# A change to a kernel

A Trainium2 kernel in raw Bass. Each change is traced through the code before it is run; then its result is given, and at the end why.

## The inputs

From the reference program:

~~~python
kernel_name = 'mk_seq_preln_d1_jaxref_r4_b1bb38'
~~~

The reference program's inputs, by name, type and shape:

~~~text
L0_attn_q_x: float32 [4, 2048, 256]
L0_attn_ln1_w: float32 [256]
L0_attn_ln1_b: float32 [256]
L0_attn_wq: float32 [256, 256]
L0_attn_bq: float32 [256]
L0_attn_wk: float32 [256, 256]
L0_attn_bk: float32 [256]
L0_attn_wv: float32 [256, 256]
L0_attn_bv: float32 [256]
L0_attn_wo: float32 [256, 256]
L0_attn_bo: float32 [256]
L0_attn_ln2_w: float32 [256]
L0_attn_ln2_b: float32 [256]
L0_attn_fc_w: float32 [256, 1024]
L0_attn_fc_b: float32 [1024]
L0_attn_proj_w: float32 [1024, 256]
L0_attn_proj_b: float32 [256]
L0_ffn_gate_w: float32 [8, 256]
L0_ffn_gate_b: float32 [8]
L0_ffn_expert_w: float32 [8, 256, 256]
L0_ffn_expert_b: float32 [8, 256]
~~~

## The kernel

This version passes the check below. Parts that the changes do not touch are left out, as marked.

~~~python
import numpy as np
from contextlib import ExitStack
import concourse.bass as bass
from concourse import mybir
BATCH, SEQ, D = 4, 2048, 256
H, HD = 16, 16
MLP = 4 * D
E = 8
TOP = 2
P = 128
NC = D // P
NM = MLP // P
T = 512
SUB = T // P
TILES = BATCH * SEQ // T
PER_BATCH = SEQ // T
RING = 4
XRING = 4
X2RING = 1
SLOTS = 4
NQ = 4
QT = T // NQ
HALF = QT // 2
TB = 4
TA = 2 * TB
GG = QT // TA
RG = 4
HG = GG // 2
ROUNDS = GG // RG
K_PARTS, Q_PARTS = (0, 1, 0), (0, 0, 1)
KP = HD * len(K_PARTS)
TERMS = tuple(zip(K_PARTS, Q_PARTS))
EPS = 1e-5
DEN_EPS = 1e-6
LAG = {"L": 0, "DS": 0, "D1": 0, "X": 0, "D2": 0, "K0": 1, "K1": 1, "VL": 1, "VT": 1, "B0": 1, "B9": 1, "Y": 2, "N": 2, "A2": 2, "R": 2, "YB": 2, "SA": 2, "N0": 2,
       "H": 2, "J7": 3, "JA": 3, "XS": 4, "J2": 4, "Z": 4, "E": 4, "F1": 7, "F3": 7, "F4": 7, "FX": 7, "XL": 7, "F2": 7}
FULL = ["L", "XS", "M1", "VL", "K0", "J2", "Y", "M2", "DS", "M3", "Z", "D1", "M4", "N0", "XL", "X", "J7", "JA", "YB", "E", "VT", "N", "D2", "K1", "A2",
        "F1", "R", "F3", "B0", "F4", "SA", "H", "FX", "B9", "F2"]
HEAD = ["L", "XS", "M1", "VL", "K0", "J2", "Y", "M2", "DS", "M3", "Z", "D1", "M4", "N0", "XL", "E", "X", "J7", "JA", "YB", "G", "VT", "N", "D2", "K1", "A2",
        "F1", "R", "F3", "B0", "F4", "SA", "H", "FX", "B9", "F2"]
def of_round(r):
    return "BC" if r[0] == "M" else r[0], int(r[1]) - 1
def rounds(name):
    out = {}
    for r in range(ROUNDS):
        c, b = {
            "pq_full0": (1, 0), "pq_free0": (1, 0), "pq_full1": (1, 0), "pq_free1": (1, 0), "rest_ready": (2, 0),
            "pt_free0": (0, r % 2 == 0), "pt_free1": (0, r % 2 == 1), "am_used": (0, 1),
            "ps_full0": (0, 2 * (r < ROUNDS - 1)), "ps_free0": (0, 2 * (r < ROUNDS - 1)),
            "ps_full1": (0, 2 * (r < ROUNDS - 1)), "ps_free1": (0, 2 * (r < ROUNDS - 1)),
            "nd_out": (0, 16 * (r % 2)), "num_in0": (0, 48 * (r == 1)), "num_in1": (0, 48 * (r == ROUNDS - 1)),
        }[name]
        out.update({f"B{r + 1}": int(b), f"C{r + 1}": c, f"M{r + 1}": int(b) + c})
    return out
INC = {
    "pt_full0": {"W1": 1, "WS": 1, "X": 1, "D2": 1, "VT": 1, "H": 1, "G": 1},
    "pt_free0": {"W1": 1, "WS": 1, "X": 1, "D2": 1, "VT": 1, "H": 1, "G": 1, **rounds("pt_free0")},
    "pt_full1": {"X": 1, "D2": 1, "VT": 1, "H": 1},
    "pt_free1": {"X": 1, "D2": 1, "VT": 1, "H": 1, **rounds("pt_free1")},
    "pq_full0": {"D2": 1, "F1": 1, "F3": 1, **rounds("pq_full0")},
    "pq_free0": {"D2": 1, "F1": 1, "F3": 1, **rounds("pq_free0")},
    "pq_full1": {"D2": 1, "F1": 1, "F3": 1, **rounds("pq_full1")},
    "pq_free1": {"D2": 1, "F1": 1, "F3": 1, **rounds("pq_free1")},
    "am_used": rounds("am_used"),
    "ps_full0": {"B0": 1, "B9": 1, "D2": 1, "A2": 1, "E": 1, **rounds("ps_full0")},
    "ps_free0": {"B0": 1, "B9": 1, "D2": 1, "A2": 1, "E": 1, **rounds("ps_free0")},
    "ps_full1": {"B0": 1, "B9": 1, "D2": 1, "A2": 1, "E": 1, **rounds("ps_full1")},
    "ps_free1": {"B0": 1, "B9": 1, "D2": 1, "A2": 1, "E": 1, **rounds("ps_free1")},
    "pj_full0": {"J7": 1, "F2": 1}, "pj_free0": {"JA": 1, "F2": 1}, "pj_full1": {"J7": 1, "F2": 1}, "pj_free1": {"JA": 1, "F2": 1},
    "x_in": {"L": 16},
    "x2_out": {"XS": 16}, "x2_in": {"XL": 16},
    "var_ready": {"DS": 1, "A2": 1}, "rstd_ready": {"DS": 1, "A2": 1},
    "varz_ready": {"J2": 1}, "rstdz_ready": {"J2": 1},
    "xhat_ready": {"D1": 1},
    "f_ready": {"D2": 2 * NC}, "hi_ready": {"D2": 2 * NC}, "lo_ready": {"D2": 2 * NC},
    "q_out": {"D2": 32}, "k_out": {"D2": 32}, "v_out": {"D2": 16},
    "kq_in0": {"K0": 192}, "kq_in1": {"K1": 192}, "v_in": {"VL": 32 * NQ},
    "nd_out": rounds("nd_out"), "num_in0": rounds("num_in0"), "num_in1": rounds("num_in1"),
    "attnT_ready": {"N": 1},
    "y_ready": {"Y": 1}, "yb_ready": {"YB": 1}, "s_ready": {"P": 1, "SA": 1},
    "h_ready": {"R": 1}, "rest_ready": rounds("rest_ready"), "h_round": {"H": NC},
    "z_ready": {"Z": 1},
    "pool_ready": {"G": 1}, "logit_ready": {"G": 1}, "gexp_ready": {"G": 1}, "gate_ready": {"G": 1},
    "acc_ready": {"P": 1, "F1": 2, "F4": 2},
    "out_stored": {"P": 16, "F2": 16},
    "dve_chain": {"N0": 2, "N": 3, "DS": 2, "A2": 2, "J2": 2, "G": 13},
    "xw_in": {"P": 16, "FX": 32 * E}, "x_mm": {"P": 1, "FX": 2 * E}, "x_ge": {"P": 1, "FX": 2 * E},
    "x_sum": {"P": 1, "FX": 2 * E},
    "choice_ready": {"G": 1}, "chosen_in": {"P": 16, "G": 64},
    "pool_chain": {"YB": 1},
}
class Place:
    def __init__(self, stage, i, base, rates):
        self.stage, self.i, self.base, self.rates = stage, i, base, rates
        self.t = i - LAG[stage] if stage in LAG else None
    def at(self, name, more=0):
        value = self.base.get(name, 0) + more
        for index, rate in self.rates:
            if rate.get(name, 0):
                value = index * rate[name] + value
        return value
def total(stages):
    out = {}
    for name, by in INC.items():
        out[name] = sum(by.get(s, 0) for s in stages)
    return out
def plus(a, b, times=1):
    return {k: a.get(k, 0) + times * b.get(k, 0) for k in INC}
def walk(eng, run):
    base = total(["P"])
    def stages(names, i, rates):
        nonlocal base
        for s in names:
            run(Place(s, i, base, rates))
            base = plus(base, total([s]))
    def loop(lo, hi, names):
        nonlocal base
        rate = total(names)
        at = base
        with eng.Fori(0, hi - lo) as k:
            stages(names, k + lo, [(k, rate)])
        base = plus(at, rate, hi - lo)
    first = ["L", "DS", "D1", "X", "D2"]
    second = ["K0", "K1", "VL", "VT", "B0", "B9"]
    late = ["XS", "J2", "Z", "E"]
    last = ["XL", "F1", "F3", "F4", "FX", "F2"]
    def without(names, *out):
        return [s for s in names if s not in out]
    stages(["DS"], 0, [])
    stages(["L"], 1, [])
    stages(["D1", "W1", "X", "D2"], 0, [])
    stages(["DS", "D1", "VL", "K0", "K1", "X", "D2", "WS", "VT", "B0", "B9"], 1, [])
    stages([s.replace("M", "B") for s in without(FULL, "J7", "JA", *late, *last)], 2, [])
    stages(without(FULL, *late, *last), 3, [])
    loop(4, 7, without(FULL, *last))
    at, rate, head = base, total(FULL), total(HEAD)
    epoch = plus(head, rate, PER_BATCH - 1)
    with eng.Fori(0, 2) as e:
        stages(HEAD, e * PER_BATCH + 7, [(e, epoch)])
        with eng.Fori(0, PER_BATCH - 1) as k:
            stages(FULL, e * PER_BATCH + k + 8, [(e, epoch), (k, rate)])
    base = plus(at, epoch, 2)
    stages(HEAD, 15, [])
    stages(without(FULL, *first), 16, [])
    stages(without(FULL, *first, *second), 17, [])
    stages(["XS", "C1", "J2", "C2", "Z", "C3", "C4", "XL", "J7", "JA", "E", "F1", "F3", "F4", "FX", "F2"], 18, [])
    stages(["XS", "J2", "Z", "XL", "E", "G", "F1", "F3", "F4", "FX", "F2"], 19, [])
    loop(20, 23, last)
def build(nc, x, wqkv, wo, fcw, pjw, gw, ew, eb, cols, rows, ident_d, mask_d, out):
    f32 = mybir.dt.float32
    f32r = mybir.dt.float32r
    ALU = mybir.AluOpType
    ACT = mybir.ActivationFunctionType
    AX = mybir.AxisListType.X
    ctx = ExitStack()
    with ctx:
        def sb(name, shape, dt=f32):
            return ctx.enter_context(nc.sbuf_tensor(name, shape, dt))
        def sem(name):
            return ctx.enter_context(nc.semaphore(name))
        w_qkv = sb("w_qkv", [P, 3, NC, D])
        w_o = sb("w_o", [P, 2, NC, D], f32r)
        w_fc = sb("w_fc", [P, 2, NC, MLP], f32r)
        w_pj = sb("w_pj", [P, 2, NM, D], f32r)
        w_g = sb("w_g", [P, NC, E])
        w_e = sb("w_e", [P, TOP, NC, D])
        b_e = sb("b_e", [P, TOP + 1, NC])
        NCOL = 4 * NC + 3 * NC + NM
        col = sb("col", [P, NCOL])
        ln1w, ln1b, ln2w, ln2b = (col[:, NC * n:NC * (n + 1)] for n in range(4))
        b_qkv = col[:, 8:8 + 3 * NC]
        b_fc = col[:, 8 + 3 * NC:8 + 3 * NC + NM]
# ... lines 173 to 227 left out
        choice_i = ctx.enter_context(nc.sbuf_tensor("choice_i", [P, 4], mybir.dt.int32))
        pt = [ctx.enter_context(nc.psum_tensor(f"pt{n}", [P, 512], f32)) for n in range(2)]
        pq = [ctx.enter_context(nc.psum_tensor(f"pq{n}", [P, 512], f32)) for n in range(2)]
        ps = [ctx.enter_context(nc.psum_tensor(f"ps{n}", [P, 512], f32)) for n in range(2)]
        pj = [ctx.enter_context(nc.psum_tensor(f"pj{n}", [P, 512], f32)) for n in range(2)]
        qk_dram = [nc.dram_tensor(f"scratch_{n}", (2, 2, 2 * NQ, D, HALF), f32, kind="Internal").ap() for n in "qk"]
        x2_dram = nc.dram_tensor("scratch_x2", (TILES, P, SUB, D), f32, kind="Internal").ap()
        v_dram = nc.dram_tensor("scratch_v", (D, T), f32, kind="Internal").ap()
        nd_dram = nc.dram_tensor("scratch_nd", (NQ, 2 * HD, H, QT), f32, kind="Internal").ap()
        S = {name: sem(name) for name in INC}
# ... lines 238 to 246 left out
        def waiter(eng, own=False):
            def wait(name, value):
                if not isinstance(value, int) or value > 0:
                    eng.wait_ge(S[name], value)
                    if own and not isinstance(value, int):
                        eng.sem_inc(held, 1)
            return wait
        def qk_bank(j):
            return (ps[j], f"ps_full{j}") if j < NC else (pt[j - NC], f"pt_full{j - NC}")
        def more_chosen(eng):
            return eng.value_load(choice_i[0:1, TOP:TOP + 1], min_val=0, max_val=1)
        @block.sync
        def _(sp):
# ... lines 260 to 267 left out
            def run(p):
                at = p.at
                if p.stage == "L":
                    for u in range(2):
                        wait(f"pj_free{u}", at(f"pj_free{u}"))
                    sp.dma_start(x_sb[:, p.t % XRING], x_t[p.t]).then_inc(S["x_in"], 16)
                if p.stage == "XS":
                    for u in range(2):
                        wait(f"pj_free{u}", at(f"pj_free{u}"))
                    sp.dma_start(x2_dram[p.t], x2_sb[:, p.t % X2RING]).then_inc(S["x2_out"], 16)
                if p.stage == "XL":
                    wait("x2_out", at("x2_out"))
                    wait("out_stored", at("out_stored"))
                    sp.dma_start(out_sb[:, :, :], x2_dram[p.t]).then_inc(S["x2_in"], 16)
                if p.stage == "D2":
                    for n, c in enumerate("qk"):
                        for m in range(NC):
                            wait("lo_ready", at("lo_ready", NC * n + m + 1))
                            sp.dma_start(qk_dram[n][p.t % 2].rearrange("w u (c p) t -> c p (w u) t", p=P)[m],
                                         hidden[:, NC * n + m].bitcast(f32).rearrange("p w (u t) -> p (w u) t", t=HALF)
                                         ).then_inc(S[f"{c}_out"], 16)
                if p.stage == "VL":
                    wait("v_out", at("v_out"))
                    for u in range(2):
                        wait(f"pt_full{u}", at(f"pt_full{u}"))
                    if isinstance(p.t, int) and p.t == 0:
                        sp.wait_ge(const_done, 4)
                    src = v_dram.rearrange("(h d) (j b t) -> j b d h t", d=HD, j=NQ, b=2)
                    for j in range(NQ):
                        for b in range(2):
                            sp.dma_start(vd[2 * j + b::2 * NQ].rearrange("p (h t) -> p h t", h=H), src[j, b]).then_inc(S["v_in"], 16)
                if p.stage in ("K0", "K1"):
                    for b in range(2):
                        wait(f"ps_full{b}", at(f"ps_full{b}"))
# ... lines 302 to 304 left out
                    for n, dst, parts in ((0, qd, Q_PARTS), (1, kd, K_PARTS)):
                        src = qk_dram[n][p.t % 2].rearrange("w (f g b) (d h) t -> w f b d g (h t)", f=2, g=2, h=H)
                        for f in range(2):
                            for r, w in enumerate(parts):
                                lo = 64 * f + r
                                sp.dma_start(dst[lo:lo + KP:len(parts), half].bitcast(f32).rearrange("p (g x) -> p g x", g=2),
                                             src[w, f, half]).then_inc(S[f"kq_in{half}"], 16)
                if p.stage in ("B2", "M2", "B4", "M4"):
                    half = int(p.stage[1]) // 2 - 1
                    part = slice(HALF * half, HALF * (half + 1))
                    wait("pt_free0", at("pt_free0"))
                    wait("pt_free1", at("pt_free1", 1))
                    sp.dma_start(nd_dram.rearrange("j e h t -> (j e) h t")[:, :, part], ot[:, :, part]).then_inc(S["nd_out"], 16)
                    wait("attnT_ready", at("attnT_ready"))
                    wait("nd_out", at("nd_out", 16))
                    for c, dst in ((0, num[:, 0]), (1, num[:, 1]), (2, den)):
                        src = nd_dram[:, P // H * c:P // H * (c + 1)].rearrange("j e h t -> (e h) j t")
                        sp.dma_start(dst.rearrange("p (j t) -> p j t", j=NQ)[:, :, part], src[:, :, part]).then_inc(S[f"num_in{half}"], 16)
                if p.stage == "FX":
                    wait("choice_ready", at("choice_ready"))
                    more = more_chosen(sp)
                    with sp.If(more > 0):
                        with sp.Fori(0, E) as e:
                            sp.wait_ge(S["x_sum"], at("x_sum", 2 * e))
                            sp.sem_inc(held, 1)
                            sp.dma_start(w_x, ew[:, e]).then_inc(S["xw_in"], 16)
                            sp.dma_start(b_e[:, TOP], eb[:, e]).then_inc(S["xw_in"], 16)
                    with sp.Else():
                        sp.sem_inc(S["xw_in"], 32 * E)
                if p.stage == "F2":
                    for u in range(2):
                        wait(f"pj_free{u}", at(f"pj_free{u}", 1))
                    sp.dma_start(out_t[p.t], out_sb[:, :, :]).then_inc(S["out_stored"], 16)
            walk(sp, run)
            sp.wait_ge(S["out_stored"], 16 * (TILES + 1))
        @block.gpsimd
        def _(pool):
            wait = waiter(pool)
            nc.gpsimd.memset(mhalf[:, :], -0.5).then_inc(const_done, 1)
            nc.gpsimd.memset(vd[:, :], 0.0).then_inc(const_done, 1)
            nc.gpsimd.memset(vb[:, :, :], 1.0).then_inc(const_done, 1)
            nc.gpsimd.memset(held_act[:, :], 0.0).then_inc(const_done, 1)
            nc.gpsimd.memset(zero[:, :], 0.0).then_inc(const_done, 1)
            for j in range(NQ):
                nc.gpsimd.memset(den_eps[32 * j:32 * (j + 1)], DEN_EPS).then_inc(const_done, 1)
                pool.wait_ge(const_done, 6 + 2 * j)
                nc.gpsimd.memset(den_eps[32 * j:32 * j + HD], 0.0).then_inc(const_done, 1)
            pool.wait_ge(const_done, 5 + 2 * NQ)
            pool.wait_ge(w_in[3], 16)
            pool.sem_inc(S["s_ready"], 1)
            pool.sem_inc(S["acc_ready"], 1)
            pool.sem_inc(S["out_stored"], 16)
            for name in ("x_mm", "x_ge", "x_sum"):
                pool.sem_inc(S[name], 1)
            pool.sem_inc(S["xw_in"], 16)
            pool.sem_inc(S["chosen_in"], 16)
            def rows_of(lo):
                return row[:, lo:lo + D].unsqueeze(1).broadcast_to([P, SUB, D])
            def run(p):
                at = p.at
                if p.stage == "DS":
                    wait("var_ready", at("var_ready", 1))
                    nc.gpsimd.tensor_tensor(rs1[:, p.t % RING], var2[:, :, :],
                                            mhalf[:, :].rearrange("p (a s) -> p a s", a=2), ALU.pow).then_inc(S["rstd_ready"], 1)
                if p.stage == "YB":
                    wait("y_ready", at("y_ready"))
                    for u in range(2):
                        wait(f"pj_free{u}", at(f"pj_free{u}"))
                    nc.gpsimd.tensor_tensor(x1[:, :, :], x1[:, :, :], rows_of(0), ALU.add).then_inc(S["yb_ready"], 1)
                    slot = x_sb[:, p.t % XRING]
                    nc.gpsimd.tensor_tensor(slot, slot, rows_of(D), ALU.add).then_inc(S["pool_chain"], 1)
                if p.stage == "A2":
                    wait("var_ready", at("var_ready", 1))
                    nc.gpsimd.tensor_tensor(rs[:, :], var2[:, 0], mhalf[:, 0:SUB], ALU.pow).then_inc(S["rstd_ready"], 1)
                if p.stage == "SA":
                    slot = x_sb[:, p.t % XRING]
                    wait("h_ready", at("h_ready"))
                    wait("acc_ready", at("acc_ready"))
                    wait("pool_chain", at("pool_chain"))
                    pool.sem_inc(held, 1)
                    nc.gpsimd.tensor_tensor(slot, slot, x1[:, :, :], ALU.add).then_inc(S["s_ready"], 1)
                if p.stage == "J2":
                    wait("varz_ready", at("varz_ready", 1))
                    nc.gpsimd.tensor_tensor(rsz[:, :], varz[:, :], mhalf[:, 0:SUB], ALU.pow).then_inc(S["rstdz_ready"], 1)
            walk(pool, run)
        @block.scalar
        def _(act):
            wait = waiter(act)
            act.wait_ge(fold_done, 1)
            act.wait_ge(const_done, 5 + 2 * NQ)
            def run(p):
                at = p.at
                if p.stage == "X":
                    wait("rest_ready", at("rest_ready"))
                    wait("acc_ready", at("acc_ready"))
                    for c in range(NC):
                        wait(f"pt_full{c}", at(f"pt_full{c}", 1))
                        nc.scalar.activation(xhT[:, c], pt[c][:, :], ACT.Identity).then_inc(S[f"pt_free{c}"], 1)
                if p.stage == "D2":
                    nc.scalar.activation(held_act[:, 1:2], held_act[:, 0:1], ACT.Exp)
                    wait("acc_ready", at("acc_ready"))
                    wait("v_out", at("v_out"))
                    for m in range(NC):
# ... lines 408 to 415 left out
                    def rounded(j):
                        wait("f_ready", at("f_ready", j + 1))
                        src = (fq, fk)[j // NC][:, j % NC]
                        nc.scalar.activation(hidden[:, j, 0], src, ACT.Identity).then_inc(S["hi_ready"], 1)
# ... lines 420 to 428 left out
                    rounded(2 * NC - 1)
                if p.stage == "VT":
                    for u in range(2):
                        wait(f"pt_full{u}", at(f"pt_full{u}", 1))
# ... lines 433 to 435 left out
                if p.stage == "H":
                    for c in range(NC):
                        wait(f"pt_full{c}", at(f"pt_full{c}", 1))
                        nc.scalar.activation(hT[:, 0, c], pt[c][:, :], ACT.Identity).then_inc(S["h_round"], 1)
                if p.stage[0] in "BCM" and p.stage not in ("B0", "B9"):
                    parts, r = of_round(p.stage)
                    for u in range(2):
                        if "C" in parts:
                            m = 2 * r + u
                            wait(f"pq_full{u}", at(f"pq_full{u}", 1))
                            if m == 0:
                                wait("acc_ready", at("acc_ready"))
                                wait("q_out", at("q_out"))
                                wait("k_out", at("k_out"))
                            wait("rest_ready", at("rest_ready", u - 1 if r else 0))
                            nc.scalar.activation(gelub[:, u], pq[u][:, :], ACT.Gelu, bias=b_fc[:, m:m + 1])
                            nc.scalar.activation(hidden[:, m % SLOTS, 0], pq[u][:, :], ACT.Gelu,
                                                 bias=b_fc[:, m:m + 1]).then_inc(S[f"pq_free{u}"], 1)
                        if "B" in parts and u == 0:
                            wait("am_used", at("am_used", 1))
                            dst = ot[:, :, :].rearrange("p h (b a g) -> p b g h a", b=2, g=HG)
# ... lines 457 to 464 left out
                if p.stage == "G":
                    wait("logit_ready", at("logit_ready", 1))
                    nc.scalar.activation(g8[:, EXP], g8[:, SHIFTED], ACT.Exp).then_inc(S["gexp_ready"], 1)
                    wait("acc_ready", at("acc_ready"))
                    wait("x_sum", at("x_sum"))
                    wait("choice_ready", at("choice_ready", 1))
                    act.sem_inc(held, 1)
                    for n in range(TOP):
                        e = act.value_load(choice_i[0:1, n:n + 1], min_val=0, max_val=E - 1)
                        act.dma_start(w_e[:, n], ew[:, e]).then_inc(S["chosen_in"], 16)
                        act.dma_start(b_e[:, n], eb[:, e]).then_inc(S["chosen_in"], 16)
                if p.stage in ("F1", "F3"):
                    if p.stage == "F3":
                        nc.scalar.activation(held_act[:, 1:2], held_act[:, 0:1], ACT.Gelu)
                    e = 0 if p.stage == "F1" else 1
                    if e == 0:
                        wait("v_out", at("v_out"))
                    wait("chosen_in", at("chosen_in"))
                    wait("acc_ready", at("acc_ready", -NC * e))
                    for m in range(NC):
                        wait(f"pq_full{m}", at(f"pq_full{m}", 1))
                        nc.scalar.activation((ge, ge3)[e][:, m], pq[m][:, :], ACT.Gelu,
                                             bias=b_e[:, e, m:m + 1]).then_inc(S[f"pq_free{m}"], 1)
                if p.stage == "FX":
                    more = more_chosen(act)
                    with act.If(more > 0):
                        wait("acc_ready", at("acc_ready"))
                        wait("v_out", at("v_out"))
                        with act.Fori(0, E) as e:
# ... lines 494 to 497 left out
                    with act.Else():
                        act.sem_inc(S["x_ge"], 2 * E)
            walk(act, run)
        @block.vector
        def _(dve):
            wait = waiter(dve)
            def run(p):
                at = p.at
                links = [0]
                def link(ins):
                    links[0] += 1
                    ins.then_inc(S["dve_chain"], 1)
                    wait("dve_chain", at("dve_chain", links[0]))
                def transposed():
                    wait("pt_full0", at("pt_full0"))
                    wait("pt_full1", at("pt_full1"))
                def hold():
                    nc.vector.memset(held_at[:, :], 0.0)
                def stats(src, into):
                    hold()
                    for s in range(SUB):
                        last = nc.vector.bn_stats(stat[:, s], src[:, s])
                    link(last)
                    hold()
                    for s in range(SUB):
                        last = nc.vector.bn_aggr(into[:, s], stat[:, s])
                    link(last)
                def normed(dst, src, mean, rstd):
                    for s in range(SUB):
                        last = nc.vector.tensor_scalar(dst[:, s], src[:, s], mean(s), rstd(s), ALU.subtract, ALU.mult)
                    return last
# ... lines 529 to 532 left out
                if p.stage == "DS":
                    if isinstance(p.t, int) and p.t == 0:
                        dve.wait_ge(x0_in, 16)
                    wait("x_in", at("x_in"))
# ... lines 537 to 570 left out
                    def rest(j):
                        wait("hi_ready", at("hi_ready", j + 1))
                        src = (fq, fk)[j // NC][:, j % NC]
                        nc.vector.tensor_tensor(hidden[:, j, 1], src, hidden[:, j, 0].bitcast(f32),
                                                ALU.subtract).then_inc(S["lo_ready"], 1)
# ... lines 576 to 584 left out
                def masked(h, k):
                    for b in range(2):
                        wait(f"ps_full{b}", at(f"ps_full{b}", k))
                        nc.vector.tensor_tensor(am[:, 2 * b + h].rearrange("p (g n) -> p g n", n=P),
                                                ps[b][:, :].rearrange("p (g n) -> p g n", n=P),
                                                mask[:, :].unsqueeze(1).broadcast_to([P, RG, P]),
                                                ALU.mult).then_inc(S[f"ps_free{b}"], 1)
                if p.stage == "B0":
                    wait("f_ready", at("f_ready"))
                    masked(0, 1)
                elif p.stage == "B9":
                    masked(1, 1)
                elif p.stage[0] in "BCM":
                    parts, r = of_round(p.stage)
                    for u in range(2):
                        if "C" in parts:
                            m = 2 * r + u
                            wait(f"pq_free{u}", at(f"pq_free{u}", 1))
                            nc.vector.tensor_tensor(hidden[:, m % SLOTS, 1], gelub[:, u], hidden[:, m % SLOTS, 0].bitcast(f32),
                                                    ALU.subtract).then_inc(S["rest_ready"], 1)
                        if "B" in parts and r < ROUNDS - 1:
                            masked(u, u + 1)
                if p.stage == "H":
# ... lines 608 to 611 left out
                def divided(half):
                    def part(tile):
                        return tile.rearrange("p c (j b t) -> p c j b t", j=NQ, b=2)[:, :, :, half]
                    d = part(nd[:, NC:NC + 1])[:, 0]
                    wait(f"num_in{half}", at(f"num_in{half}"))
                    link(nc.vector.reciprocal(d, d))
                    for c in range(NC):
                        n = part(num)[:, c]
                        last = nc.vector.tensor_tensor(n, n, d, ALU.mult)
                    link(last)
                if p.stage == "N0":
                    divided(0)
                if p.stage == "N":
# ... lines 625 to 627 left out
                if p.stage == "Y":
                    wait("s_ready", at("s_ready"))
                    wait("h_ready", at("h_ready"))
                    normed(x1, x_sb[:, slot], lambda s: m1[:, s, 0:1], lambda s: r1[:, 1, s:s + 1]).then_inc(S["y_ready"], 1)
                if p.stage == "A2":
                    wait("yb_ready", at("yb_ready"))
                    for u in range(2):
# ... lines 635 to 641 left out
                if p.stage == "R":
                    wait("rstd_ready", at("rstd_ready"))
                    wait("lo_ready", at("lo_ready"))
                    normed(hn, x1, lambda s: mv[:, s, 0:1], lambda s: rs[:, s:s + 1]).then_inc(S["h_ready"], 1)
                if p.stage == "JA":
                    x2 = x2_sb[:, p.t % X2RING]
                    wait("s_ready", at("s_ready"))
                    wait("x2_out", at("x2_out"))
                    wait("z_ready", at("z_ready"))
                    for u in range(2):
                        wait(f"pj_full{u}", at(f"pj_full{u}"))
                        nc.vector.tensor_tensor(x2[:, 2 * u:2 * u + 2], pj[u][:, :].rearrange("p (s d) -> p s d", d=D),
                                                x_sb[:, p.t % XRING, 2 * u:2 * u + 2], ALU.add).then_inc(S[f"pj_free{u}"], 1)
                if p.stage == "J2":
                    x2 = x2_sb[:, p.t % X2RING]
                    for u in range(2):
# ... lines 658 to 665 left out
                if p.stage == "G":
# ... lines 667 to 679 left out
                    link(nc.vector.tensor_scalar(g8[:, CHOSEN], g8[:, LOGIT], g8[:, TOP8, 1:2], None, ALU.is_ge))
                    link(nc.vector.tensor_tensor(g8[:, RANK], g8[:, CHOSEN], row[:, 2 * D + E:2 * D + 2 * E], ALU.mult))
                    hold()
                    link(nc.vector.max(g8[:, RANK8], g8[:, RANK]))
                    nc.vector.tensor_scalar(choice[:, 0:TOP], g8[:, RANK8, 0:TOP], -1.0, float(E), ALU.mult, ALU.add)
                    link(nc.vector.tensor_scalar(choice[:, TOP:TOP + 1], g8[:, RANK8, TOP:TOP + 1], 0.0, None, ALU.is_gt))
                    link(nc.vector.tensor_scalar(choice[:, 0:TOP], choice[:, 0:TOP], float(E - 1), None, ALU.min))
                    wait("out_stored", at("out_stored"))
                    wait("chosen_in", at("chosen_in"))
                    nc.vector.tensor_copy(choice_i[:, 0:3], choice[:, 0:3]).then_inc(S["choice_ready"], 1)
                    wait("gexp_ready", at("gexp_ready", 1))
                    link(nc.vector.tensor_tensor(g8[:, EXP], g8[:, EXP], g8[:, CHOSEN], ALU.mult))
                    link(nc.vector.reduce_sum(gs[:, 2:3], g8[:, EXP], AX))
                    link(nc.vector.reciprocal(gs[:, 3:4], gs[:, 2:3]))
                    link(nc.vector.tensor_scalar(g8[:, GATE], g8[:, EXP], gs[:, 3:4], None, ALU.mult))
                    nc.vector.scalar_tensor_tensor(g8[:, REST], g8[:, RANK], g8[:, RANK8, TOP - 1:TOP], g8[:, GATE],
                                                   ALU.is_lt, ALU.mult)
                    for n in range(TOP):
                        last = nc.vector.scalar_tensor_tensor(g8[:, ONE + n], g8[:, RANK], g8[:, RANK8, n:n + 1],
                                                              g8[:, GATE], ALU.is_equal, ALU.mult)
                    link(last)
                    nc.vector.reduce_sum(gtop[:, :], g8[:, ONE:ONE + TOP], AX).then_inc(S["gate_ready"], 1)
                if p.stage == "F1":
                    wait("gate_ready", at("gate_ready"))
                    for m in range(NC):
                        wait(f"pq_free{m}", at(f"pq_free{m}", 1))
                        nc.vector.tensor_scalar(acc[:, m], ge[:, m], gtop[:, 0:1], None, ALU.mult).then_inc(S["acc_ready"], 1)
                if p.stage == "F4":
                    for m in range(NC):
                        wait(f"pq_free{m}", at(f"pq_free{m}"))
                        wait("acc_ready", at("acc_ready", m))
                        nc.vector.scalar_tensor_tensor(acc[:, m], ge3[:, m], gtop[:, 1:2], acc[:, m],
                                                       ALU.mult, ALU.add).then_inc(S["acc_ready"], 1)
                if p.stage == "FX":
                    more = more_chosen(dve)
                    with dve.If(more > 0):
                        with dve.Fori(0, E) as e:
                            for m in range(NC):
                                dve.wait_ge(S["x_ge"], at("x_ge", 2 * e + m + 1))
                                nc.vector.scalar_tensor_tensor(acc[:, m], ge[:, m], g8[:, REST, bass.ds(e, 1)], acc[:, m],
                                                               ALU.mult, ALU.add).then_inc(S["x_sum"], 1)
                    with dve.Else():
                        dve.sem_inc(S["x_sum"], 2 * E)
                if p.stage == "F2":
                    wait("x2_in", at("x2_in"))
                    for u in range(2):
                        wait(f"pj_full{u}", at(f"pj_full{u}", 1))
                        o = out_sb[:, 2 * u:2 * u + 2]
                        nc.vector.tensor_tensor(o, pj[u][:, :].rearrange("p (s d) -> p s d", d=D), o,
                                                ALU.add).then_inc(S[f"pj_free{u}"], 1)
            walk(dve, run)
        @block.tensor
        def _(pe):
            wait = waiter(pe)
            for n in range(3):
                pe.wait_ge(w_in[n], 16)
            features_copied = []
            def run(p):
                at = p.at
                def bank_q(n, k):
                    wait(f"pq_free{n}", at(f"pq_free{n}", k))
                def transposed(bank, src, c):
                    for s in range(SUB):
                        last = nc.tensor.transpose(bank[:, P * s:P * (s + 1)], src[:, s, P * c:P * (c + 1)], ident[:, :])
                    return last
                def transposes(src):
                    for c in range(NC):
                        wait(f"pt_free{c}", at(f"pt_free{c}"))
                        transposed(pt[c], src, c).then_inc(S[f"pt_full{c}"], 1)
                def expert(w, m):
                    for c in range(NC):
                        last = nc.tensor.matmul(pq[m][:, :], w[:, c, P * m:P * (m + 1)], zT[:, p.t % RING, c],
                                                start=(c == 0), stop=(c == NC - 1))
                    return last
                def copied(k):
                    for c in range(2):
                        wait(f"pt_free{c}", at(f"pt_free{c}", k))
# ... lines 757 to 776 left out
                if p.stage == "D2":
                    for c in range(NC):
                        wait(f"pt_free{c}", features_copied[c])
                    for j in (4, 5, 0, 1, 2, 3):
                        bank, full = (pq[j % 2], f"pq_full{j % 2}") if j >= 2 * NC else qk_bank(j)
                        free = full.replace("full", "free")
                        wait(free, at(free))
# ... lines 784 to 786 left out
                        last.then_inc(S[full], 1)
                if p.stage == "VT":
                    wait("v_in", at("v_in"))
                    for u in range(2):
# ... lines 791 to 794 left out
                def scores(r, h):
                    def group(src, j, g):
                        lo = P * HG * (j % 2)
                        return src[64 * (j // 2):64 * (j // 2) + KP, r // 2, lo + RG * (r % 2) + g:lo + P * HG:HG]
                    for g in range(RG):
                        for j in (h, h + 2):
                            last = nc.tensor.matmul(ps[j // 2][:, P * g:P * (g + 1)], group(kd, j, g), group(qd, j, g),
                                                    start=True, stop=True)
                            if g == RG - 1:
                                last.then_inc(S[f"ps_full{j // 2}"], 1)
                def weighted(r):
                    for g in range(RG):
                        for j in range(NQ):
                            last = nc.tensor.matmul(pt[r % 2][32 * j:32 * j + 32, P * g:P * (g + 1)], vb[:, GG * j + RG * r + g],
                                                    am[:, j, P * g:P * (g + 1)], start=True, stop=True)
                    last.then_inc(S["am_used"], 1)
                def down(m):
# ... lines 812 to 814 left out
                    for n, (a, b) in enumerate(TERMS):
                        for u in range(2):
                            for s in range(2):
                                lo = P * (2 * u + s)
                                end = m == NM - 1 and n == len(TERMS) - 1 and s == 1
                                last = nc.tensor.matmul(pj[u][:, D * s:D * (s + 1)], hidden[:, m % SLOTS, a, lo:lo + P], w_pj[:, b, m],
                                                        start=(m == 0 and n == 0 and s == 0), stop=end)
                            if end:
                                last.then_inc(S[f"pj_full{u}"], 1)
                def up(m):
                    bank_q(m % 2, 0)
                    if m == 0:
                        wait("h_round", at("h_round"))
                        copied(0)
                    order = [(a, b, c) for a, cb in ((0, (0, 1)), (1, (0,))) for c in range(NC) for b in cb]
                    for n, (a, b, c) in enumerate(order):
                        last = nc.tensor.matmul(pq[m % 2][:, :], w_fc[:, b, c, P * m:P * (m + 1)], hT[:, a, c],
                                                start=(n == 0), stop=(n == len(order) - 1))
                    last.then_inc(S[f"pq_full{m % 2}"], 1)
                if p.stage == "B0":
                    wait("kq_in0", at("kq_in0"))
                if p.stage in ("B0", "B9"):
                    for b in range(2):
                        wait(f"ps_free{b}", at(f"ps_free{b}"))
                    scores(0, p.stage == "B9")
                elif p.stage[0] in "BCM":
                    parts, r = of_round(p.stage)
                    for u in range(2):
                        if "C" in parts:
                            up(2 * r + u)
                        if "B" in parts and u == 0:
                            for c in (0, 1) if r == 0 else (r % 2,):
                                wait(f"pt_free{c}", at(f"pt_free{c}"))
                            for b in range(2):
                                wait(f"ps_free{b}", at(f"ps_free{b}"))
                            weighted(r)
                        if "B" in parts and r < ROUNDS - 1:
                            for b in range(2):
                                wait(f"ps_free{b}", at(f"ps_free{b}", u))
                            if r + 1 == ROUNDS // 2:
                                wait("kq_in1", at("kq_in1"))
                            scores(r + 1, u)
                        if "C" in parts and 2 * r + u:
                            wait("rest_ready", at("rest_ready", u))
                            down(2 * r + u - 1)
                if p.stage == "J7":
                    wait("rest_ready", at("rest_ready"))
                    down(NM - 1)
                if p.stage == "A2":
                    if isinstance(p.t, int) and p.t == 0:
                        pe.wait_ge(split_done, 6)
                    wait("attnT_ready", at("attnT_ready"))
                    for u in range(2):
                        wait(f"ps_free{u}", at(f"ps_free{u}"))
                        for s in range(2):
                            for c in range(NC):
                                lo = P * (2 * u + s)
                                for n, (a, b) in enumerate(TERMS):
                                    last = nc.tensor.matmul(ps[u][:, D * s:D * (s + 1)], attnT[:, a, c, lo:lo + P],
                                                            w_o[:, b, c], start=(c == 0 and n == 0),
                                                            stop=(c == NC - 1 and n == len(TERMS) - 1))
                        last.then_inc(S[f"ps_full{u}"], 1)
                if p.stage == "H":
# ... lines 878 to 884 left out
                if p.stage == "G":
                    wait("pool_ready", at("pool_ready", 1))
                    wait("pt_free0", at("pt_free0"))
                    for c in range(NC):
                        last = nc.tensor.matmul(pt[0][:, 0:E], pb128[:, c], w_g[:, c], start=(c == 0), stop=(c == NC - 1))
                    last.then_inc(S["pt_full0"], 1)
                if p.stage in ("F1", "F3"):
                    wait("chosen_in", at("chosen_in"))
                    for m in range(NC):
                        bank_q(m, 0)
                        expert(w_e[:, 0 if p.stage == "F1" else 1], m).then_inc(S[f"pq_full{m}"], 1)
                if p.stage == "FX":
                    more = more_chosen(pe)
                    with pe.If(more > 0):
                        bank_q(0, 0)
                        bank_q(1, 0)
                        pe.sem_inc(held, 1)
                        with pe.Fori(0, E) as e:
                            pe.wait_ge(S["xw_in"], at("xw_in", 32 * e + 32))
                            pe.wait_ge(S["x_sum"], at("x_sum", 2 * e))
                            for m in range(NC):
                                expert(w_x, m).then_inc(S["x_mm"], 1)
                        wait("x_sum", at("x_sum", 2 * E))
                    with pe.Else():
                        pe.sem_inc(S["x_mm"], 2 * E)
                if p.stage == "F2":
                    wait("acc_ready", at("acc_ready"))
                    for u in range(2):
                        wait(f"pj_free{u}", at(f"pj_free{u}"))
                        for s in range(2):
                            for m in range(NC):
                                lo = P * (2 * u + s)
                                last = nc.tensor.transpose(pj[u][:, D * s + P * m:D * s + P * (m + 1)],
                                                           acc[:, m, lo:lo + P], ident[:, :])
                        last.then_inc(S[f"pj_full{u}"], 1)
            walk(pe, run)
def kernel(**inputs):
    import concourse.bacc as bacc
    from concourse.bass_utils import run_bass_kernel_spmd
    get = {k.replace("L0_", ""): np.asarray(v) for k, v in inputs.items()}
    def chunks(w):
        return np.moveaxis(w.reshape(-1, P, *w.shape[1:]), 1, 0)
    def heads_inner(w):
        return np.swapaxes(w.reshape(*w.shape[:-1], H, HD), -1, -2).reshape(w.shape)
    arrays = {
        "x": get["attn_q_x"].reshape(BATCH * SEQ, D),
        "wqkv": np.stack([chunks(heads_inner(get["attn_wq"])), chunks(heads_inner(get["attn_wk"])), chunks(get["attn_wv"])], 1),
        "wo": chunks(get["attn_wo"].reshape(H, HD, D).transpose(1, 0, 2).reshape(D, D)),
        "fcw": chunks(get["attn_fc_w"]),
        "pjw": chunks(get["attn_proj_w"]),
        "gw": chunks(get["ffn_gate_w"].T),
        "ew": np.stack([chunks(w.T) for w in get["ffn_expert_w"]], 1),
        "eb": np.stack([chunks(b) for b in get["ffn_expert_b"]], 1),
        "cols": np.concatenate([chunks(heads_inner(get[n]) if n in ("attn_bq", "attn_bk") else get[n]) for n in (
            "attn_ln1_w", "attn_ln1_b", "attn_ln2_w", "attn_ln2_b", "attn_bq", "attn_bk", "attn_bv", "attn_fc_b")], 1),
        "rows": np.tile(np.concatenate([get["attn_bo"], get["attn_proj_b"], get["ffn_gate_b"],
# ... lines 941 to 946 left out
    for name, a in arrays.items():
        a = np.ascontiguousarray(a)
        maps[f"in_{name}"] = a
        args.append(nc.dram_tensor(f"in_{name}", a.shape, mybir.dt.from_np(a.dtype), kind="ExternalInput").ap())
    out = nc.dram_tensor("out", (BATCH * SEQ, D), mybir.dt.float32, kind="ExternalOutput").ap()
# ... lines 952 to 955 left out
~~~

## The check

Each version is built for the chip and then run in the instruction-level simulator with its race detector on. The run must end, and the outputs must be finite and agree with the reference within bounds. A version can fail by a data race, a semaphore race, a deadlock, NaN or inf, wrong values, a read of memory that it has not written, or a refusal by the build. The simulator fills memory that was never written with NaN and refuses most reads of bytes that still belong to an earlier tile.

## Change 1, to the kernel above

~~~diff
--- before.py
+++ after.py
@@ -33,7 +33,7 @@
 EPS = 1e-5
 DEN_EPS = 1e-6
 LAG = {"L": 0, "DS": 0, "D1": 0, "X": 0, "D2": 0, "K0": 1, "K1": 1, "VL": 1, "VT": 1, "B0": 1, "B9": 1, "Y": 2, "N": 2, "A2": 2, "R": 2, "YB": 2, "SA": 2, "N0": 2,
-       "H": 2, "J7": 3, "JA": 3, "XS": 4, "J2": 4, "Z": 4, "E": 4, "F1": 7, "F3": 7, "F4": 7, "FX": 7, "XL": 7, "F2": 7}
+       "H": 2, "J7": 3, "JA": 3, "XS": 4, "J2": 4, "Z": 4, "E": 4, "F1": 7, "F3": 7, "F4": 7, "FX": 7, "XL": 7, "F2": 7, "F9": 8}
 FULL = ["L", "XS", "M1", "VL", "K0", "J2", "Y", "M2", "DS", "M3", "Z", "D1", "M4", "N0", "XL", "X", "J7", "JA", "YB", "E", "VT", "N", "D2", "K1", "A2",
         "F1", "R", "F3", "B0", "F4", "SA", "H", "FX", "B9", "F2"]
 HEAD = ["L", "XS", "M1", "VL", "K0", "J2", "Y", "M2", "DS", "M3", "Z", "D1", "M4", "N0", "XL", "E", "X", "J7", "JA", "YB", "G", "VT", "N", "D2", "K1", "A2",
@@ -66,7 +66,7 @@
     "ps_free0": {"B0": 1, "B9": 1, "D2": 1, "A2": 1, "E": 1, **rounds("ps_free0")},
     "ps_full1": {"B0": 1, "B9": 1, "D2": 1, "A2": 1, "E": 1, **rounds("ps_full1")},
     "ps_free1": {"B0": 1, "B9": 1, "D2": 1, "A2": 1, "E": 1, **rounds("ps_free1")},
-    "pj_full0": {"J7": 1, "F2": 1}, "pj_free0": {"JA": 1, "F2": 1}, "pj_full1": {"J7": 1, "F2": 1}, "pj_free1": {"JA": 1, "F2": 1},
+    "pj_full0": {"J7": 1, "F2": 1, "F9": 1, "F9": 1}, "pj_free0": {"JA": 1, "F2": 1, "F9": 1, "F9": 1}, "pj_full1": {"J7": 1, "F2": 1, "F9": 1, "F9": 1}, "pj_free1": {"JA": 1, "F2": 1, "F9": 1, "F9": 1},
     "x_in": {"L": 16},
     "x2_out": {"XS": 16}, "x2_in": {"XL": 16},
     "var_ready": {"DS": 1, "A2": 1}, "rstd_ready": {"DS": 1, "A2": 1},
@@ -82,7 +82,7 @@
     "z_ready": {"Z": 1},
     "pool_ready": {"G": 1}, "logit_ready": {"G": 1}, "gexp_ready": {"G": 1}, "gate_ready": {"G": 1},
     "acc_ready": {"P": 1, "F1": 2, "F4": 2},
-    "out_stored": {"P": 16, "F2": 16},
+    "out_stored": {"P": 16, "F2": 16, "F9": 16},
     "dve_chain": {"N0": 2, "N": 3, "DS": 2, "A2": 2, "J2": 2, "G": 13},
     "xw_in": {"P": 16, "FX": 32 * E}, "x_mm": {"P": 1, "FX": 2 * E}, "x_ge": {"P": 1, "FX": 2 * E},
     "x_sum": {"P": 1, "FX": 2 * E},
@@ -90,9 +90,10 @@
     "pool_chain": {"YB": 1},
 }
 class Place:
-    def __init__(self, stage, i, base, rates):
+    def __init__(self, stage, i, base, rates, overlapped):
         self.stage, self.i, self.base, self.rates = stage, i, base, rates
         self.t = i - LAG[stage] if stage in LAG else None
+        self.overlapped = overlapped
     def at(self, name, more=0):
         value = self.base.get(name, 0) + more
         for index, rate in self.rates:
@@ -111,7 +112,7 @@
     def stages(names, i, rates):
         nonlocal base
         for s in names:
-            run(Place(s, i, base, rates))
+            run(Place(s, i, base, rates, "F9" in names))
             base = plus(base, total([s]))
     def loop(lo, hi, names):
         nonlocal base
@@ -141,11 +142,14 @@
             stages(FULL, e * PER_BATCH + k + 8, [(e, epoch), (k, rate)])
     base = plus(at, epoch, 2)
     stages(HEAD, 15, [])
-    stages(without(FULL, *first), 16, [])
-    stages(without(FULL, *first, *second), 17, [])
+    ends = ["XS", "M1", "VL", "K0", "J2", "Y", "M2", "M3", "Z", "M4", "N0", "XL", "J7", "JA", "YB", "E", "VT", "N", "K1",
+            "F1", "F3", "F4", "A2", "R", "SA", "B0", "H", "FX", "B9", "F2"]
+    stages(ends, 16, [])
+    stages(without(ends, *second), 17, [])
     stages(["XS", "C1", "J2", "C2", "Z", "C3", "C4", "XL", "J7", "JA", "E", "F1", "F3", "F4", "FX", "F2"], 18, [])
-    stages(["XS", "J2", "Z", "XL", "E", "G", "F1", "F3", "F4", "FX", "F2"], 19, [])
-    loop(20, 23, last)
+    stages(["XS", "J2", "Z", "XL", "E", "G", "F1", "F3", "F4", "FX"], 19, [])
+    loop(20, 23, ["F1", "F9", "XL", "F3", "F4", "FX"])
+    stages(["F9"], 23, [])
 def build(nc, x, wqkv, wo, fcw, pjw, gw, ew, eb, cols, rows, ident_d, mask_d, out):
     f32 = mybir.dt.float32
     f32r = mybir.dt.float32r
@@ -331,7 +335,7 @@
                             sp.dma_start(b_e[:, TOP], eb[:, e]).then_inc(S["xw_in"], 16)
                     with sp.Else():
                         sp.sem_inc(S["xw_in"], 32 * E)
-                if p.stage == "F2":
+                if p.stage in ("F2", "F9"):
                     for u in range(2):
                         wait(f"pj_free{u}", at(f"pj_free{u}", 1))
                     sp.dma_start(out_t[p.t], out_sb[:, :, :]).then_inc(S["out_stored"], 16)
@@ -701,6 +705,9 @@
                     nc.vector.reduce_sum(gtop[:, :], g8[:, ONE:ONE + TOP], AX).then_inc(S["gate_ready"], 1)
                 if p.stage == "F1":
                     wait("gate_ready", at("gate_ready"))
+                    if p.overlapped:
+                        for u in range(2):
+                            wait(f"pj_full{u}", at(f"pj_full{u}", 1))
                     for m in range(NC):
                         wait(f"pq_free{m}", at(f"pq_free{m}", 1))
                         nc.vector.tensor_scalar(acc[:, m], ge[:, m], gtop[:, 0:1], None, ALU.mult).then_inc(S["acc_ready"], 1)
@@ -720,7 +727,7 @@
                                                                ALU.mult, ALU.add).then_inc(S["x_sum"], 1)
                     with dve.Else():
                         dve.sem_inc(S["x_sum"], 2 * E)
-                if p.stage == "F2":
+                if p.stage in ("F2", "F9"):
                     wait("x2_in", at("x2_in"))
                     for u in range(2):
                         wait(f"pj_full{u}", at(f"pj_full{u}", 1))
@@ -907,7 +914,7 @@
                         wait("x_sum", at("x_sum", 2 * E))
                     with pe.Else():
                         pe.sem_inc(S["x_mm"], 2 * E)
-                if p.stage == "F2":
+                if p.stage in ("F2", "F9"):
                     wait("acc_ready", at("acc_ready"))
                     for u in range(2):
                         wait(f"pj_free{u}", at(f"pj_free{u}"))
~~~

### Trace

1. Hunks in order.
- `LAG` gains `"F9": 8`: tile index t = i - 8 for the new stage.
- `INC` for `pj_full0/1` and `pj_free0/1` gains `"F9": 1`, written twice in each dict.
- `out_stored` gains `"F9": 16`. `acc_ready` and `x2_in` are not altered.
- `Place` takes `overlapped`, and `stages` passes `"F9" in names`.
- `walk`: i = 16 and 17 use a new list `ends`; i = 19 loses `F2`; the loop 20..22 runs `["F1", "F9", "XL", "F3", "F4", "FX"]`; a final `["F9"]` runs at 23.
- SP: the output store runs for F2 and F9.
- DVE F1: when `overlapped`, waits `pj_full0/1` at +1 before writing `acc`.
- DVE F2/F9: adds `pj[u]` into `out_sb`.
- PE F2/F9: transposes `acc` into `pj[u]`.

2. The duplicated keys. A Python dict literal with a repeated key keeps one entry, so each F9 counts 1. One F9 on PE makes one increment of `pj_full{u}` per u, and one F9 on DVE makes one of `pj_free{u}` per u. The counts match the code.

3. Tile coverage. F1 runs at i = 7..14 in the nested loops (t = 0..7), then i = 15, 16, 17, 18, 19 (t = 8..12), then 20..22 (t = 13..15). F2 runs for t = 0..11, because i = 19 lost it. F9 runs at i = 20, 21, 22 for t = 12, 13, 14 and at 23 for t = 15. Every tile is stored once. `out_stored` ends at 16 + 12·16 + 4·16 = 272 = 16·(TILES + 1), which is what SP waits for at the end. Inside the loop p.t is k + 12, an affine index as before.

4. The `ends` list against the old order. Old tail: `K1, A2, F1, R, F3, B0, F4, SA, H, FX, B9, F2`. New tail: `K1, F1, F3, F4, A2, R, SA, B0, H, FX, B9, F2`. The set is the same, so totals do not change.
Does the ps bank order still agree? E, A2, B0, B9 keep their order on PE and DVE, and each takes `ps_free` from its own base. The pq banks see F1 then F3 as before. Nothing printed in A2 or R touches `ge`, `ge3` or `acc`.
Does the Pool order introduce a cycle? SA waits `h_ready` (R, now just before it), `acc_ready` (F4, before it on DVE) and `pool_chain`. DVE reaches F4, A2 and R in order; A2 waits `yb_ready` from Pool's YB, which stands ahead of Pool's A2 and SA. There is no backward edge.
Is B0 on DVE stuck? It waits `f_ready` and `ps_full`; PE B0 waits `kq_in0` and the ps banks freed by DVE A2, which comes earlier. This makes progress. Parts of A2 and H are left out, and nothing is claimed about them.

5. i = 19 without F2. G on DVE waits `out_stored` and `chosen_in` from earlier stages: 16 + 12·16 = 208 for `out_stored`, reached by the F2 stores of t = 0..11. XL at 19 loads tile 12 into `out_sb` after the same 208. F1, F3, F4 and FX at 19 run with `overlapped` False, as F9 is not in that list. So `acc` holds tile 12 at the end of i = 19.

6. Semaphore values on entry to the loop.
`acc_ready`: 1 from the Pool preamble plus 4 for each of 13 tiles (F1 2, F4 2) = 53. FX increments `x_sum`, not this one.
`pj_full{u}`: J7 for 16 tiles (i = 3..18) plus F2 for 12 tiles = 28.
`pj_free{u}`: JA 16 plus F2 12 = 28.

7. How `at` evaluates inside the loop. `stages` does `run(Place(s, i, base, rates, ...))` and then `base = plus(base, total([s]))`. At the loop's F1, base is the entry value. At the loop's F9, base already contains F1's contribution, `"F1": 2` for `acc_ready`.

8. First trip, k = 0, per engine.
- PE F1: waits `chosen_in`, `pq_free`; issues `expert(w_e[:, 0], m)` into pq0 and pq1, increments `pq_full`.
- ACT F1: waits `acc_ready` at 53 (met), then `pq_full`; writes `ge`, increments `pq_free`.
- DVE F1: `gate_ready`, then, since F9 is in the names, `wait(f"pj_full{u}", at(f"pj_full{u}", 1))` = 29 for u = 0, 1. Only after that come the two `tensor_scalar` writes of `acc` with `then_inc(S["acc_ready"], 1)`.
- PE F9: `wait("acc_ready", at("acc_ready"))`. By step 7 this is 53 + 2 = 55. After it come the transposes and `last.then_inc(S[f"pj_full{u}"], 1)`, which would raise 28 to 29.

9. Can anything else meet either wait? `acc_ready` grows only in the Pool preamble, DVE F1 and DVE F4. DVE F4 comes after DVE F1 in DVE's stream, and F1 is blocked. So 53 stays and 55 is not reached. `pj_full{u}` grows in PE J7, F2 and F9. No J7 or F2 remains after i = 18, and F9 sits behind its own `acc_ready` wait. So 28 stays.
Is the `acc_ready` wait perhaps lowered for F9? The PE hunk alters only the condition to `if p.stage in ("F2", "F9"):`; the wait line beneath is unchanged context with no offset. The ACT F3 stage shows the form such an offset takes, `at("acc_ready", -NC * e)`, and F9 has nothing of the kind.
DVE waits for PE's transposes while PE waits for DVE's F1 writes: a cycle of two.

10. Remaining places. SP at the first loop trip passes to F9 and waits `pj_free{u}` at 29, from DVE F9, which is behind DVE F1; it stalls too. ACT gets through F1 and then halts in F3: its `acc_ready` wait of 53 is met, but PE's F3 expert matmuls lie behind PE F9. No engine can break the cycle. The final `["F9"]` at 23 would wait for `acc_ready` 65, consistent with F4 of tile 15, but it is never reached.

11. Does an unordered access come earlier? Up to i = 19 the changes are the reorder in step 4 and the removed F2. With F2 gone from 19, no new access of `acc`, `pj` or `out_sb` is added there. In the loop no instruction overwrites `acc` before the block. No race was found in the printed lines.

12. Weighing. The circular wait at i = 20, DVE F1 on `pj_full` 29 against PE F9 on `acc_ready` 55, holds on every schedule and does not depend on data or on lines left out. The riskier possibility of a race in the reordered tails has no evidence. The forecast is a hang in the first trip of the last loop.

Verdict before the run: it deadlocks (chance of passing: 3 in 100).

### Result

The version deadlocked.

~~~text
DeadlockException: Deadlock detected!
simulate(): machine quiescent with 7 timeline(s) still parked — deadlock:
  Core 0: PE waits for DVE, DVE waits for PE.
  The program has branches, so an instruction said to be still to come may never run.
  Core 0: PE is stuck at I-10550 (RegisterAlu, just before kernel.py:924): acc_ready (Sem149) is 53 and must be >= 55. DVE I-6133 (TensorScalarPtr, kernel.py:713) would add 1, but comes 2 instructions after I-6127, where DVE is stuck; 3 more instructions would add to it.
  Core 0: DVE is stuck at I-6127 (EventSemaphore, just before kernel.py:713): pj_full0 (Sem113) is 28 and must be >= 29. PE I-10555 (Matmult, kernel.py:924) would add 1, but comes 4 instructions after I-10550, where PE is stuck; 1 more instruction would add to it.
  Core 0: PL is stuck at I-10650 (EventSemaphore): barrier_Pool_Activation_PE_DVE_SP_gather (Sem96) is 0 and must be >= 4. ACT I-10641 (Drain) would add 1, but comes 22 instructions after I-3419, where ACT is stuck; 3 more instructions would add to it.
  Core 0: SP is stuck at I-1411 (EventSemaphore, just before kernel.py:341): pj_free0 (Sem114) is 28 and must be >= 29. DVE I-6142 (TensorTensor, kernel.py:735) would add 1, but comes 6 instructions after I-6127, where DVE is stuck; 1 more instruction would add to it.
  Core 0: ACT is stuck at I-3419 (Activation, kernel.py:490): pq_full0 (Sem104) is 107 and must be >= 108. PE I-10540 (Matmult, kernel.py:758) adds 1 on each pass of its loop, and PE is stuck in that loop at I-10550; 1 more instruction would add to it.
~~~

## Trying a fix

Steps 8 and 9 already found this fault. In the message PE is stuck with `acc_ready` at 53 of 55, and DVE with `pj_full0` at 28 of 29. A repair must drop F1's `NC` increments from F9's wait inside the loop, and keep the full 65 for the last F9 at 23.

~~~diff
--- before.py
+++ after.py
@@ -916,5 +916,5 @@
                         pe.sem_inc(S["x_mm"], 2 * E)
                 if p.stage in ("F2", "F9"):
-                    wait("acc_ready", at("acc_ready"))
+                    wait("acc_ready", at("acc_ready", -NC if p.stage == "F9" and p.rates else 0))
                     for u in range(2):
                         wait(f"pj_free{u}", at(f"pj_free{u}"))
~~~

In the loop PE now waits for 53, 57 and 61, the F4 totals of the tile still in `acc`. DVE F1 adds its increments only after the transposes, so none is miscounted. The last F9 has empty `p.rates` and waits for 65; F2 keeps its count. XL follows the store by `out_stored`. Remaining risk: the reordered tails at 16 and 17 may share storage declared in left-out lines, though the run got past them. Chance of passing: 88 in 100.

The patched version passed the check.

The pass confirms that the lowered target frees the last loop and that the lone F9 at 23 still completes, with no race reported; the patched version was not run on a chip. The patch cures the fault and gives up nothing of the change. Storage declared in left-out lines stays unread.

## Why change 1 failed

The rule: `at` adds up every stage placed earlier in the list, so a consumer moved behind the next producer also waits for that producer's increments. If the producer waits for the consumer, neither can move. Before the change the same wait stood in F2, after F1 and F4 of its own tile, and no F1 waited for `pj_full`. A chip would hang too: by the code each wait needs an increment queued behind the other engine's wait.

The trace in hindsight. Steps 7 to 9 decided it: base advances past F1 before F9 is evaluated, while DVE F1 waits for the transposes. Step 10's stalls of SP and of ACT in F3 hold as well. The failing run reached the last loop, which settles that the reordered tails of step 4 did not block; the pass of the patched version supports step 11's finding of no race, within the simulator. Step 4 left the unprinted parts of A2 and H open, and rightly so.

To carry over. When a consumer stage is moved behind the next producer in program order, recompute every cumulative semaphore target: it now includes the next producer's increments, and if that producer waits for the consumer, the two deadlock. Check separately a last consumer that has no following producer, since it needs the full count.
